# A change to a kernel

A Trainium2 kernel in raw Bass. Each change is traced through the code before it is run; then its result is given, and at the end why.

## The inputs

From the reference program:

~~~python
kernel_name = 'mk_seq_postln_d2_jaxref_r8_4c3368'
~~~

The reference program's inputs, by name, type and shape:

~~~text
L0_attn_x: float32 [4, 1024, 128]
L0_attn_w_qkv: float32 [8, 16, 48]
L0_attn_w_proj: float32 [8, 16, 16]
L0_attn_b_proj: float32 [128]
L0_ffn_W_router: float32 [128, 8]
L0_ffn_b_router: float32 [8]
L0_ffn_W1: float32 [8, 128, 512]
L0_ffn_b1: float32 [8, 512]
L0_ffn_W2: float32 [8, 512, 128]
L0_ffn_b2: float32 [8, 128]
L1_attn_a: float32 [128]
L1_attn_b: float32 [128]
L1_attn_out_w: float32 [128, 128]
L1_attn_out_b: float32 [128]
L1_attn_n1_w: float32 [128]
L1_attn_n2_w: float32 [128]
L1_attn_w1_w: float32 [512, 128]
L1_attn_w1_b: float32 [512]
L1_attn_w2_w: float32 [512, 128]
L1_attn_w2_b: float32 [512]
L1_attn_w3_w: float32 [128, 512]
L1_attn_w3_b: float32 [128]
L1_ffn_wqkv: float32 [2, 128, 1536]
L1_ffn_q_scale: float32 [2, 64]
L1_ffn_k_scale: float32 [2, 64]
L1_ffn_wo: float32 [2, 512, 128]
L1_ffn_ln_g: float32 [2, 128]
L1_ffn_ln_b: float32 [2, 128]
L1_ffn_w1: float32 [2, 128, 682]
L1_ffn_b1: float32 [2, 682]
L1_ffn_w2: float32 [2, 341, 128]
L1_ffn_b2: float32 [2, 128]
~~~

## The kernel

This version passes the check below. Parts that the changes do not touch are left out, as marked.

~~~python
from contextlib import ExitStack
import numpy as np
import concourse.bass as bass
from concourse import mybir
ALU = mybir.AluOpType
ACT = mybir.ActivationFunctionType
AX = mybir.AxisListType
F32 = mybir.dt.float32
BF16 = mybir.dt.bfloat16
U32 = mybir.dt.uint32
P = 128
B, N, C = 4, 1024, 128
T = B * N
NT = T // P
NS = T // 512
TB = N // P
H0, D0, G0 = 16, 8, 8
HG = 4
NG = B * H0 // HG
# ... lines 20 to 23 left out
NE, FE = 8, 512
HE = FE // P
# ... lines 26 to 30 left out
DIMF = 341
# ... lines 32 to 36 left out
class Chain:
    def __init__(self, eng, sem, settled):
        self.settled = settled
        self.eng, self.sem, self.base, self.n, self.done = eng, sem, 0, 0, 0
    def loop(self, turn, per):
        self.done += self.n
        self.base, self.n, self.per = self.done + turn * per, 0, per
    def close(self, turns):
        assert self.n == self.per, (self.n, self.per)
        self.done += turns * self.per
        self.base, self.n = self.done, 0
    def link(self, ins, settle=False):
        self.n += 1
        ins.then_inc(self.sem, 1)
        self.eng.wait_ge(self.sem, self.base + self.n)
        if settle:
            self.settle()
    def settle(self):
        self.eng.nop().then_inc(self.settled, 1)
# ... lines 56 to 65 left out
def network_kernel(nc, d, out):
    ctx = ExitStack()
    with ctx:
# ... lines 69 to 72 left out
        def sb(name, shape, dt=F32, at=ctx):
            return at.enter_context(nc.sbuf_tensor(name, shape, dt))
        PS = ctx.enter_context(nc.psum_tensor("PS", [P, 8, 512], F32))
        parts_dram = nc.dram_tensor("parts_dram", [2, 3, B * P, N], BF16, kind="Internal").ap()
        max_dram = nc.dram_tensor("max_dram", [NBUF, 3, HG * N], BF16, kind="Internal").ap()
        x_tm = sb("x_tm", [P, NT, C])
        ident = sb("ident", [P, P])
        identb = sb("identb", [P, P], BF16)
        o_all = sb("o_all", [P, NG, 2, HG, HG * D0])
        neghalf = sb("neghalf", [P, 8])
        wq_bd = sb("wq_bd", [P, 3 * C])
        wp_bd = sb("wp_bd", [P, C])
        bp_row = sb("bp_row", [P, C])
        wr = sb("wr", [P, NE])
        br_row = sb("br_row", [P, NE])
        b2s = sb("b2s", [NE, C])
        iota8 = sb("iota8", [P, NE])
        cols1 = sb("cols1", [P, 4])
        a_tanh = sb("a_tanh", [P, 1])
        b1c = sb("b1c", [P, NE * HE])
        at = ExitStack()
        v_all = sb("v_all", [P, NG, TB, HG * D0], at=at)
        vaug = sb("vaug", [P, NBUF, TB, HG, 32], at=at)
        qst = sb("qst", [P, NBUF, HG, N], BF16, at=at)
        kst = sb("kst", [P, NBUF, HG, N], BF16, at=at)
        osb = sb("osb", [P, N], at=at)
# ... lines 99 to 104 left out
        xcm = sb("xcm", [P, T], at=pre)
        qk32 = sb("qk32", [P, 2, 2, N], at=pre)
        parts = sb("parts", [P, 2, 2, 3, N], BF16, at=pre)
        res = sb("res", [P, N], at=pre)
        pre.close()
        probs = sb("probs", [P, 2, HG, N], at=at)
        at.close()
        rt = ExitStack()
        x_cm = sb("x_cm", [P, T], at=rt)
# ... lines 114 to 119 stand in the diff
        y1 = sb("y1", [P, 2, 4, C], at=pj)
        xs = sb("xs", [P, 2, 4, C], at=pj)
        xc = sb("xc", [P, 2, 512], at=pj)
        st6 = sb("st6", [P, 2, 4, 6], at=pj)
        mv = sb("mv", [P, 2, 4, 2], at=pj)
        rstd = sb("rstd", [P, 2, 4], at=pj)
        lg = sb("lg", [P, 2, 4, NE], at=pj)
        v8 = sb("v8", [P, 2, 4, 8], at=pj)
        ix8 = sb("ix8", [P, 2, 4, 8], U32, at=pj)
        ixf = sb("ixf", [P, 2, 4, 2], at=pj)
        gap = sb("gap", [P, 2, 4], at=pj)
        e2 = sb("e2", [P, 2, 4], at=pj)
        wpair = sb("wpair", [P, 2, 3, 4], at=pj)
        hot = sb("hot", [P, 2, 2, 4, NE], at=pj)
# ... lines 134 to 140 stand in the diff
        ow = sb("ow", [P, C], at=dd)
        ob_row = sb("ob_row", [P, C], at=dd)
        w3b_row = sb("w3b_row", [P, C], at=dd)
        wu = sb("wu", [P, HID1], at=dd)
        wg = sb("wg", [P, HID1], at=dd)
        w3 = sb("w3", [P, H1, C], at=dd)
        gu_b = sb("gu_b", [P, 2, H1], at=dd)
        yin = sb("yin", [P, 2, 4, C], at=dd)
        x2 = sb("x2", [P, 2, 4, C], at=dd)
        x3 = sb("x3", [P, 2, 4, C], at=dd)
        xr = sb("xr", [P, 2, 4, C], at=dd)
# ... lines 152 to 155 left out
        u_cm = sb("u_cm", [P, N], at=dd)
        y_cm = sb("y_cm", [P, N], at=dd)
        sg = sb("sg", [P, 2, 512], at=dd)
        hm = sb("hm", [P, H1, 512], at=dd)
        dd.close()
        lo = ExitStack()
        x5 = sb("x5", [P, NT, C], at=lo)
        h_all = sb("h_all", [P, B, N + 1], at=lo)
        n_all = o_all[:].rearrange("p g a t c -> p (g a t c)")
        wl = sb("wl", [P, L2, 3 * INNER], at=lo)
        wo = sb("wo", [P, L2, PAIRS, C], at=lo)
        ff1 = sb("ff1", [P, L2, 2, HF * P], at=lo)
        ff2 = sb("ff2", [P, L2, HF, C], at=lo)
        ffb1 = sb("ffb1", [P, L2, 2, HF], at=lo)
        ffb2 = sb("ffb2", [P, L2, C], at=lo)
# ... lines 171 to 175 left out
        yl = sb("yl", [P, 2, 4, C], at=lo)
# ... lines 177 to 210 left out
        (st_ready, exp_done, av_done, o_evac, ring_ready, ring_used, maxsplit, max_stored, out_norm) = \
            sems("st_ready exp_done av_done o_evac ring_ready ring_used maxsplit max_stored out_norm")
        attn_done = sem("attn_done")
        (ost_ready, oT_done, ocm_ready, proj_done, sum_ready, var_ready, rstd_ready, x1_ready, x1T_done) = \
            sems("ost_ready oT_done ocm_ready proj_done sum_ready var_ready rstd_ready x1_ready x1T_done")
        (xc_ready, route_done, gap_ready, e2_ready, wts_ready, wT_done, wT_ready, b2_done, acc_ready) = \
            sems("xc_ready route_done gap_ready e2_ready wts_ready wT_done wT_ready b2_done acc_ready")
        (cm_ready, experts_loaded, out_stored) = \
            sems("cm_ready experts_loaded out_stored")
# ... lines 220 to 248 left out
        RING, VALUES = 5, 3
# ... lines 250 to 263 left out
        def attention_bodies(eng, body):
# ... lines 265 to 268 left out
            with eng.Fori(0, NFULL // NBUF) as it:
                three(it)
            for g in range(NFULL, NG):
                body(g // NBUF, g % NBUF, ring_base(g), ring_base(g) % 3, g + 1 < NG, g + 2 < NG)
        def norm_stats(dve, ch, src, st, mvx, h, ready, square=None):
            for t in range(4):
                ins = dve.bn_stats(st[:, h, t, :], src[:, t, :])
            ch.link(ins, settle=True)
            for t in range(4):
                ins = dve.bn_aggr(mvx[:, h, t, :], st[:, h, t, :])
            if square is not None:
                ch.link(ins)
                ch.link(dve.tensor_tensor(square[:, h, :], mvx[:, h, :, 0], mvx[:, h, :, 0], ALU.mult))
                ins = dve.tensor_tensor(mvx[:, h, :, 1], mvx[:, h, :, 1], square[:, h, :], ALU.add)
            ins.then_inc(ready, 1)
        def rstds(pool, ch, pairs, base, ready, done, mvx, r):
            def pair(i):
                ch.loop(i, 2)
                for h in range(2):
                    pool.wait_ge(ready, base + i * 2 + h + 1)
                    ch.settle()
                    ch.link(pool.tensor_scalar(r[:, h, :], mvx[:, h, :, 1], EPS, None, ALU.add))
                    pool.tensor_tensor(r[:, h, :], r[:, h, :], neghalf[:, 0:4], ALU.pow).then_inc(done, 1)
            with pool.Fori(0, pairs) as i:
                pair(i)
            ch.close(pairs)
        def turn4(pe, bank, src, done):
            for t in range(4):
                mm = pe.transpose(PS[:, bank, t * P:(t + 1) * P], src(t), ident[:])
            mm.then_inc(done, 1)
        def four(bank):
# ... lines 300 to 305 stand in the diff
            with eng.Fori(0, NT // 4 - 2) as it:
                if ch is not None:
                    ch.loop(it, 4 * per)
                for r in range(4):
                    step(it * 4 + (4 + r), r, True, True, True)
            if ch is not None:
                ch.close(NT // 4 - 2)
            for i in range(NT - 4, NT + 2):
                step(i, i % 4, i < NT, i <= NT, True)
        def settle(eng):
            eng.nop().then_inc(act_settled, 1)
        def wait(eng, what, value):
            if not isinstance(value, int) or value > 0:
                eng.wait_ge(what, value)
        block = ctx.enter_context(nc.Block())
        @block.sync
        def _(sp):
            for b in range(B):
                sp.dma_start(xcm[:, b * N:(b + 1) * N], d["x_cm"][:, b * N:(b + 1) * N]).then_inc(xcm_loaded[b], 16)
                if b == 0:
                    sp.wait_ge(blocks_zeroed, 2)
                    for g in range(G0):
                        c = C // G0
# ... lines 329 to 332 left out
            sp.dma_start(x_tm[:], d["x_tm"]).then_inc(x_loaded, 16)
            sp.dma_start(bp_row[:], d["b_proj"].partition_broadcast(P)).then_inc(weights_loaded, 16)
# ... lines 335 to 339 left out
            sp.dma_start(iota8[:], d["iota8"].partition_broadcast(P)).then_inc(weights_loaded, 16)
# ... lines 341 to 375 left out
            sp.wait_ge(out_norm, 2 * NG + 1)
# ... lines 377 to 379 left out
            sp.wait_ge(moe_added, NS * NE + 2)
# ... lines 381 to 390 left out
            sp.dma_start(out, x_tm[:]).then_inc(out_stored, 16)
            sp.wait_ge(out_stored, 16)
        @block.gpsimd
        def _(pool):
# ... lines 395 to 410 left out
            PERB = 2
            with pool.Fori(0, B) as b:
                ch.loop(b, PERB)
                for h in range(2):
# ... lines 415 to 417 left out
                    pool.tensor_tensor(rstd[:, h, :], rstd[:, h, :], neghalf[:, 0:4], ALU.pow)\
                        .then_inc(rstd_ready, 1)
# ... lines 420 to 425 left out
            for l in range(L2):
                def step(i, r, proj, scores, output):
                    n, u = l * NT + i, r % 2
                    if proj:
                        pool.wait_ge(qpart_ready, n + 1)
                        wait(pool, qT_done, n)
                        pool.tensor_tensor(qkr[:, 0, :], prod[:, 0, 0, :], prod[:, 0, 1, :], ALU.add).then_inc(q_rot, 1)
# ... lines 433 to 439 left out
                        wait(pool, wexp_done, (n - 1) * H2)
# ... lines 441 to 443 left out
                        wait(pool, kT_done, n)
# ... lines 445 to 452 left out
        def _(act):
            for credit in (o_evac, h_ready):
                act.nop().then_inc(credit, 1)
            for b in range(B):
# ... lines 457 to 460 left out
                act.activation(qk32[:, p2, 0, :], PS[:, 0:2, :].rearrange("p a b -> p (a b)"), ACT.Copy,
                               scale=float(D0) ** -0.5).then_inc(q_evac, 1)
                act.wait_ge(k_done, b + 1)
                act.activation(qk32[:, p2, 1, :], PS[:, 2:4, :].rearrange("p a b -> p (a b)"), ACT.Copy)\
                   .then_inc(k_evac, 1)
                act.wait_ge(v_done, b + 1)
                for t in range(2):
                    act.activation(
                        v_all[:, b * HG:(b + 1) * HG, 4 * t:4 * t + 4, :].rearrange("p g t c -> p t g c"),
                        PS[:, 4 + t, :].rearrange("p (t g c) -> p t g c", t=4, g=HG), ACT.Copy)\
# ... lines 471 to 484 left out
            def body(it, u, used, phase, nxt, aft):
                g = it * NBUF + u
                for kt in range(1, TB):
                    exps(it, u, kt)
                if nxt:
                    exps(*later(it, u, 1), 0)
                act.wait_ge(av_done, g * (2 * TB) + 2 * TB + 1)
                act.wait_ge(out_norm, g * 2 + 1)
                for t in range(2):
# ... lines 494 to 525 stand in the diff
                for h in range(2):
                    act.wait_ge(z_ready, b * 2 + 1)
                    settle(act)
                    act.activation(yin[:, h, :, :], x_tm[:, bass.ds(b * TB + h * 4, 4), :], ACT.Copy)\
                       .then_inc(yin_ready, 1)
            with act.Fori(0, NS) as i:
                for t in range(H1):
                    act.wait_ge(g_done, i * H1 + t + 1)
                    act.wait_ge(gate_done, i * H1 + t + 1)
                    act.activation(sg[:, t % 2, :], PS[:, t % 2, :], ACT.Silu, bias=gu_b[:, 1, t:t + 1])\
                       .then_inc(silu_done, 1)
            act.wait_ge(z_added, NS + 1)
            def to_shifted(b, h, base):
                act.wait_ge(xlT_done, base + b * 2 + h + 1 + 1)
                settle(act)
                act.activation(h_all[0:64, b, h * 512:h * 512 + 512], PS[0:64, 4 * h, :], ACT.Copy)
                act.activation(h_all[64:P, b, h * 512 + 1:h * 512 + 513], PS[64:P, 4 * h, :], ACT.Copy)\
                   .then_inc(h_ready, 1)
            with act.Fori(0, B) as b:
                for h in range(2):
                    act.wait_ge(xlT_done, b * 2 + 1)
                    settle(act)
                    act.activation(yl[:, h, :, :], x_tm[:, bass.ds(b * TB + h * 4, 4), :], ACT.Copy)\
# ... lines 549 to 552 left out
            def keep_tile(i, u):
                at = (i % TB) * P
                act.activation(hs[:, u, :], h_all[:, i // TB, bass.ds(at, P)], ACT.Copy).then_inc(hs_ready, 1)
            for l in range(L2):
                act.wait_ge(h_ready, (2 * l + 1) * NS + 1)
                def step(i, r, proj, scores, output):
                    n, u = l * NT + i, r % 2
                    if scores:
                        act.wait_ge(qT_done, n)
                        wait(act, sc_done, 2 * (n - 1))
# ... lines 563 to 567 left out
                    if proj:
                        wait(act, ssq_ready, 2 * n)
# ... lines 570 to 573 left out
                        wait(act, pv_done, 4 * (n - 2))
                        act.activation(vring[:, r, :], PS[:, 2, :], ACT.Copy).then_inc(v_kept, 1)
                        if not (isinstance(i, int) and i == NT - 1):
                            keep_tile(i + 1, 1 - u)
                    if output:
                        act.wait_ge(pT_done, 4 * (n - 2) + 1)
                        wait(act, pv_done, 4 * (n - 2) - 1)
                        act.activation(pT[:, 0, :, :, :].rearrange("p a b c -> p (a b c)"), PS[:, 5, :], ACT.Copy)\
                           .then_inc(pTa_ready, 1)
                    for c in range(2):
                        if scores:
                            j = n - 1
                            act.wait_ge(max_ready, 2 * j + c + 1)
                            if c == 0:
                                wait(act, pT_done, 4 * (j - 1))
# ... lines 589 to 593 left out
                        if output and c == 0:
                            act.wait_ge(pv_done, 4 * (n - 2) + 4)
                            wait(act, wo_done, n - 2)
# ... lines 597 to 635 left out
        def _(pe):
# ... lines 637 to 640 left out
            for b in range(B):
                pe.wait_ge(xcm_loaded[b], 16)
                for w, (done, evac) in enumerate(((q_done, q_evac), (k_done, k_evac))):
                    if b:
                        pe.wait_ge(evac, b)
                    for t in range(2):
                        mm = pe.matmul(PS[:, 2 * w + t, :], wq_bd[:, w * C:(w + 1) * C],
                                       xcm[:, b * N + 512 * t:b * N + 512 * t + 512], start=True, stop=True)
                    mm.then_inc(done, 1)
                if b:
                    pe.wait_ge(v_evac, 2 * b)
                for t in range(TB):
                    mm = pe.matmul(PS[:, 4 + t // 4, (t % 4) * P:(t % 4 + 1) * P],
                                   xcm[:, b * N + t * P:b * N + (t + 1) * P], wq_bd[:, 2 * C:3 * C],
                                   start=True, stop=True)
                mm.then_inc(v_done, 1)
# ... lines 657 to 685 left out
            def value_unit(it, u, kt, half):
# ... lines 687 to 692 left out
                for h in range(HG):
                    mm = pe.matmul(PS[32 * h:32 * h + 32, VALUES + half, :], vaug[:, u, kt, h, :],
                                   probs[:, kt % 2, h, 512 * half:512 * half + 512],
                                   start=(kt == 0), stop=(kt == TB - 1))
                mm.then_inc(av_done, 1)
            def out_turn(it, u, half):
                pe.wait_ge(o_evac, (it * NBUF + u) * 2 + half + 1 + 1)
                bank = ring_slot()
                for t in range(4):
                    mm = pe.transpose(PS[:, bank, t * P:(t + 1) * P],
                                      osb[:, 512 * half + t * P:512 * half + (t + 1) * P], ident[:])
                mm.then_inc(ring_ready, 1)
# ... lines 705 to 711 left out
            def body(it, u, used, phase, nxt, aft):
# ... lines 713 to 721 left out
                    for i in range(2 * HG):
                        for x in units[i:i + 1]:
                            max_unit(*x)
                        if kt < TB:
                            score_unit(it, u, kt, i)
                        elif nxt:
                            score_unit(*later(it, u, 1), 0, i)
                        if i % HG == HG - 1:
                            value_unit(it, u, kt - 1, i // HG)
# ... lines 731 to 775 stand in the diff
                        pe.matmul(PS[:, t, :], w1s[:, e, t * P:(t + 1) * P], x_cm[:, bass.ds(i * 512, 512)],
                                  start=True, stop=True).then_inc(up_done, 1)
                def down(e):
                    m = i * NE + e
                    pe.wait_ge(relu_done, m * HE + 2 * HE)
                    pe.wait_ge(moe_added, m + 1)
                    for t in range(4):
                        for k in range(HE):
                            mm = pe.matmul(PS[:, 4 + e % 2, t * P:(t + 1) * P], hid[:, e % 2, k, t * P:(t + 1) * P],
                                           w2s[:, e, k, :], start=(k == 0), stop=(k == HE - 1))
                    mm.then_inc(down_done, 1)
                up(0)
# ... lines 788 to 794 stand in the diff
                    pe.wait_ge(xr_ready, b * 4 + h + 1)
                    turn4(pe, 4 * h, lambda t: xr[:, h, t, :], xrT_done)
                pe.wait_ge(scanned, b + 1)
                for h in range(2):
                    for t in range(4):
                        mm = pe.matmul(PS[:, 4 * h + 1, t * P:(t + 1) * P], y_cm[:, h * 512 + t * P:h * 512 + (t + 1) * P],
                                       ow[:], start=True, stop=True)
                    mm.then_inc(ssm_done, 1)
                for h in range(2):
                    pe.wait_ge(xr_ready, b * 4 + 2 + h + 1)
                    turn4(pe, 4 * h + 2, lambda t: xr[:, h, t, :], xrT2_done)
# ... lines 806 to 808 left out
            with pe.Fori(0, NS) as i:
                for t in range(H1):
                    pe.wait_ge(gate_done, i * H1 + t + 1)
                    for w, done, bank in ((wg, g_done, 0), (wu, u_done, 2)):
                        pe.matmul(PS[:, bank + t % 2, :], w[:, t * P:(t + 1) * P], x_n[:, bass.ds(i * 512, 512)],
                                  start=True, stop=True).then_inc(done, 1)
                pe.wait_ge(gate_done, i * H1 + H1 + 2)
                wait(pe, z_added, i + 1)
                for t in range(4):
                    for k in range(H1):
                        mm = pe.matmul(PS[:, 4, t * P:(t + 1) * P], hm[:, k, t * P:(t + 1) * P], w3[:, k, :],
                                       start=(k == 0), stop=(k == H1 - 1))
                mm.then_inc(mlp_done, 1)
            pe.wait_ge(late_loaded, 16 * 10)
            def turned_inputs(src, ready, base):
                with pe.Fori(0, B) as b:
                    for h in range(2):
                        pe.wait_ge(ready, base + b * 2 + h + 1)
                        wait(pe, h_ready, base + b * 2 + 1)
                        turn4(pe, 4 * h, lambda t: src[:, h, t, :], xlT_done)
            turned_inputs(xl, xl_ready, 0)
            pe.wait_ge(h_ready, NS + 1)
            for l in range(L2):
                def step(i, r, proj, scores, output):
                    n, u = l * NT + i, r % 2
                    j, m, w = n - 1, n - 2, 1 - u
                    if scores:
                        pe.wait_ge(q_rot, j + 1)
                        wait(pe, pTd_ready, 3 * m - 1)
                        turn4(pe, 5, lambda c: qkr[:, 0, c * P:(c + 1) * P], qT_done)
                        pe.wait_ge(k_rot, j + 1)
                        wait(pe, pTd_ready, 3 * m)
                        turn4(pe, 6, lambda c: qkr[:, 1, c * P:(c + 1) * P], kT_done)
                    if proj:
                        pe.wait_ge(hs_ready, n + 1)
                        for k, (done, free) in enumerate(((qp_done, qpart_ready), (kp_done, kpart_ready),
                                                          (vp_done, v_kept))):
                            wait(pe, free, n)
                            if k == 0:
                                wait(pe, sq_ready, 2 * n)
                            pe.matmul(PS[:, k, :], hs[:, u, :], wl[:, l, k * INNER:(k + 1) * INNER],
                                      start=True, stop=True).then_inc(done, 1)
                    def half_scores(c):
                        pe.wait_ge(qz_ready, j + 1)
                        pe.wait_ge(kwin_ready, j + 1)
                        wait(pe, wexp_done, H2 * j + 4 * c)
                        for h in range(4 * c, 4 * c + 4):
                            to = PS[:, 3 + h % 4 // 2, (h % 2) * 192:(h % 2) * 192 + 192]
                            pe.matmul(to, identb[:], mask[:, (i - 1) % TB, :], start=True, stop=False)
                            mm = pe.matmul(to, qz[:, h // 2, h % 2, :], kwin[:, w, h // 2, 64:256],
                                           start=False, stop=True)
                        mm.then_inc(sc_done, 1)
# ... lines 861 to 873 left out
                    def values(c):
                        if c == 0:
                            pe.wait_ge(v_kept, m + 1)
                            wait(pe, xw_ready, m)
# ... lines 878 to 880 left out
                        for chunk in range(2):
                            v = vring[:, (r + 1 + chunk) % 4, :]
                            for k in range(2):
                                h = 2 * c + k
                                mm = pe.matmul(PS[64 * k:64 * k + 64, 7, c * P:(c + 1) * P], v[:, h * DH:(h + 1) * DH],
                                               pT[:, c % 2, k, chunk, :], start=(chunk == 0), stop=(chunk == 1))
                        mm.then_inc(pv_done, 1)
# ... lines 888 to 901 left out
                    if output:
                        pe.wait_ge(oTs_ready, m + 1)
                        for c in range(PAIRS):
                            mm = pe.matmul(PS[:, 7, 0:C], oT[:, c, :], wo[:, l, c, :], start=(c == 0),
                                           stop=(c == PAIRS - 1))
                        mm.then_inc(wo_done, 1)
# ... lines 908 to 921 left out
                with pe.Fori(0, NS) as i:
# ... lines 923 to 929 left out
                    wait(pe, ff_added, l * NS + i + 1)
                    for t in range(4):
                        for k in range(HF):
                            mm = pe.matmul(PS[:, 4, t * P:(t + 1) * P], hf[:, k, t * P:(t + 1) * P], ff2[:, l, k, :],
                                           start=(k == 0), stop=(k == HF - 1))
                    mm.then_inc(ff_done, 1)
# ... lines 936 to 939 left out
        def _(dve):
# ... lines 941 to 956 left out
            def fill_v(g, u):
                src = v_all[:, g, :, :].rearrange("p t (h c) -> p t h c", h=HG)
                dve.tensor_scalar(vaug[:, u, :, :, 0:D0], src, 1.0, None, ALU.mult).then_inc(vaug_ready, 1)
# ... lines 960 to 967 left out
            def split_max(it, u, used):
# ... lines 969 to 971 left out
                dve.tensor_scalar(mneg[:, 1, :], mneg[:, 0, :], -1.0, None, ALU.mult).then_inc(maxsplit, 1)
# ... lines 973 to 991 left out
            def body(it, u, used, phase, nxt, aft):
# ... lines 993 to 997 left out
                for n, (what, i) in enumerate(ring_uses(nxt, aft, True)):
                    bank = ring_bank(phase + n)
                    if what in ("next", "after"):
# ... lines 1001 to 1005 left out
                    elif what == "out":
                        ps = PS[:, bank, :].rearrange("p (t h c) -> p t h c", t=4, h=HG)
                        dve.wait_ge(ring_ready, used + n + 1)
                        ch.link(dve.reciprocal(orec[:, i, :, :, :], ps[:, :, :, D0:D0 + 1]))
                        dve.tensor_tensor(o_all[:, g, i, :, :].rearrange("p t (h c) -> p t h c", h=HG),
                                          ps[:, :, :, 0:D0], orec[:, i, :, :, :].broadcast_to([P, 4, HG, D0]), ALU.mult)\
                           .then_inc(ring_used, 1)
                        dve.nop().then_inc(out_norm, 1)
            def body_chained(it, u, used, phase, nxt, aft):
                if not isinstance(it, int):
                    if u == 0:
                        ch.loop(it, NBUF * 3)
                elif u == NFULL % NBUF and it == NFULL // NBUF:
                    ch.close(NFULL // NBUF)
# ... lines 1020 to 1053 stand in the diff
                    ch.link(ins)
                    dve.tensor_tensor(gap[:, h, :], v8[:, h, :, 1], v8[:, h, :, 0], ALU.subtract).then_inc(gap_ready, 1)
                    for t in range(4):
# ... lines 1057 to 1086 stand in the diff
                    dve.wait_ge(moe_added, m + 2)
                    for t in range(4):
                        x = x_tm[:, i * 4 + t, :]
                        ins = dve.scalar_tensor_tensor(out=x, in0=PS[:, 4 + e % 2, t * P:(t + 1) * P],
# ... lines 1091 to 1096 stand in the diff
                ch.loop(b, 23)
                for h in range(2):
                    dve.wait_ge(yin_ready, b * 2 + h + 1)
                    norm_stats(dve, ch, yin[:, h, :, :], st6d, mvd, h, var2_ready)
                for h in range(2):
                    dve.wait_ge(rstd2_ready, b * 6 + h + 1)
                    for t in range(4):
                        ins = dve.tensor_scalar(x2[:, h, t, :], yin[:, h, t, :], mvd[:, h, t, 0:1],
                                                rsd[:, h, t:t + 1], ALU.subtract, ALU.mult)
                    ch.link(ins)
                    norm_stats(dve, ch, x2[:, h, :, :], st6d, mvd, h, var2_ready, sqd)
                for h in range(2):
                    dve.wait_ge(rstd2_ready, b * 6 + 2 + h + 1)
                    for t in range(4):
                        ins = dve.tensor_scalar(xr[:, h, t, :], x2[:, h, t, :], rsd[:, h, t:t + 1], None, ALU.mult)
                    ins.then_inc(xr_ready, 1)
                for h in range(2):
                    dve.wait_ge(xrT_done, b * 2 + h + 1)
                    ins = dve.tensor_scalar(u_cm[:, h * 512:h * 512 + 512], PS[:, 4 * h, :], cols1[:, 2:3], cols1[:, 1:2],
                                            ALU.mult, ALU.mult)
                ch.link(ins)
                dve.tensor_tensor_scan(y_cm[:], a_tanh[:].broadcast_to([P, N]), u_cm[:], 0.0, ALU.mult, ALU.add)\
                   .then_inc(scanned, 1)
                for h in range(2):
                    dve.wait_ge(ssm_done, b * 2 + h + 1)
                    ch.link(dve.tensor_tensor(x3[:, h, :, :], four(4 * h + 1), x2[:, h, :, :], ALU.add))
                    ch.link(dve.tensor_tensor(x3[:, h, :, :], x3[:, h, :, :], every4(ob_row[:]), ALU.add))
                    norm_stats(dve, ch, x3[:, h, :, :], st6d, mvd, h, var2_ready, sqd)
                for h in range(2):
                    dve.wait_ge(rstd2_ready, b * 6 + 4 + h + 1)
                    for t in range(4):
                        ins = dve.tensor_scalar(xr[:, h, t, :], x3[:, h, t, :], rsd[:, h, t:t + 1], None, ALU.mult)
                    ins.then_inc(xr_ready, 1)
                for h in range(2):
                    ch.link(dve.tensor_tensor(x2[:, h, :, :], x2[:, h, :, :], x3[:, h, :, :], ALU.add))
                    dve.tensor_tensor(x_tm[:, bass.ds(b * TB + h * 4, 4), :], x2[:, h, :, :], every4(w3b_row[:]), ALU.add)\
                       .then_inc(z_ready, 1)
                for h in range(2):
                    dve.wait_ge(xrT2_done, b * 2 + h + 1)
                    dve.tensor_scalar(x_n[:, bass.ds(b * N + h * 512, 512)], PS[:, 4 * h + 2, :], cols1[:, 3:4], None,
                                      ALU.mult).then_inc(xn_ready, 1)
# ... lines 1138 to 1140 left out
            with dve.Fori(0, NS) as i:
                for t in range(H1):
# ... lines 1143 to 1145 left out
                    dve.scalar_tensor_tensor(out=hm[:, t, :], in0=PS[:, 2 + t % 2, :], scalar=gu_b[:, 0, t:t + 1],
                                             in1=sg[:, t % 2, :], op0=ALU.add, op1=ALU.mult).then_inc(gate_done, 1)
                dve.wait_ge(mlp_done, i + 2)
                x = x_tm[:, bass.ds(i * 4, 4), :]
                dve.tensor_tensor(x, four(4), x, ALU.add).then_inc(z_added, 1)
# ... lines 1151 to 1172 left out
            for l in range(L2):
                for k in range(2):
                    qs = qks[:, l, k, :]
                    ins = dve.tensor_tensor(rotl[:, 2 * k, :, :], rot[:, 2 * k, :, :],
                                            qs.unsqueeze(1).broadcast_to([P, TB, DH]), ALU.mult)
                    for a, b2 in ((0, 32), (32, 0)):
                        ins = dve.tensor_tensor(rotl[:, 2 * k + 1, :, a:a + 32], rot[:, 2 * k + 1, :, a:a + 32],
                                                qs[:, b2:b2 + 32].unsqueeze(1).broadcast_to([P, TB, 32]), ALU.mult)
                ch.link(ins)
                def step(i, r, proj, scores, output):
                    n, u = l * NT + i, r % 2
                    j, m, w = n - 1, n - 2, 1 - u
                    def parts(k, ready, rotated):
                        dve.wait_ge(sq_ready, 2 * n + k + 1)
                        wait(dve, rotated, n)
# ... lines 1188 to 1191 left out
                        for to, of in ((0, 32), (32, 0)):
                            ins = dve.tensor_tensor(b2[:, :, to:to + 32], src[:, :, of:of + 32],
# ... lines 1194 to 1196 left out
                    def turned_probs(c):
                        dve.wait_ge(pT_done, 4 * m + c + 1)
                        wait(dve, pv_done, 4 * m + c - 1)
# ... lines 1200 to 1217 left out
                    if scores:
                        dve.wait_ge(kT_done, j + 1)
                        wait(dve, sc_done, 2 * j)
# ... lines 1221 to 1228 left out
                    if proj:
                        for k in range(2):
                            dve.tensor_reduce(ssq[:, u, k, :], sqb[:, k, :].rearrange("p (h c) -> p h c", h=H2),
                                              AX.X, ALU.add).then_inc(ssq_ready, 1)
# ... lines 1233 to 1240 left out
                    if output:
                        dve.wait_ge(wo_done, m + 1)
                        x = x_tm[:, i - 2, :]
                        dve.tensor_tensor(x, PS[:, 7, 0:C], x, ALU.add).then_inc(xw_ready, 1)
# ... lines 1245 to 1249 left out
                with dve.Fori(0, B) as b:
# ... lines 1251 to 1260 left out
                    for h in range(2):
                        dve.wait_ge(xrT_done, NS + l * NS + b * 2 + h + 1)
                        dve.tensor_scalar(n_all[:, bass.ds(b * N + h * 512, 512)], PS[:, 4 * h + 2, :],
                                          lgb[:, 0, l:l + 1], lgb[:, 1, l:l + 1], ALU.mult, ALU.add).then_inc(n_ready, 1)
# ... lines 1265 to 1267 left out
                with dve.Fori(0, NS) as i:
                    ch.loop(i, 1)
                    for t in range(HF):
# ... lines 1271 to 1273 left out
                        wait(dve, ff_done, l * NS + i + 1)
                        dve.scalar_tensor_tensor(out=hf[:, t, :], in0=PS[:, 5 + t, :], scalar=ffb1[:, l, 0, t:t + 1],
                                                 in1=sgf[:, t, :], op0=ALU.add, op1=ALU.mult).then_inc(fgate_done, 1)
# ... lines 1277 to 1279 left out
                    dve.tensor_tensor(x, x, every4(ffb2[:, l, :]), ALU.add).then_inc(ff_added, 1)
# ... lines 1281 to 1315 left out
    return mask, np.ascontiguousarray(rot.astype(f)), np.arange(NE, dtype=f)
# ... lines 1317 to 1321 left out
    d["iota8"] = nc.inline_tensor(iota, name="expert_numbers")[:]
    network_kernel(nc, d, out)
def layout(i):
    hid = DIMF
# ... lines 1326 to 1369 left out
~~~

## The check

Each version is built for the chip and then run in the instruction-level simulator with its race detector on. The run must end, and the outputs must be finite and agree with the reference within bounds. A version can fail by a data race, a semaphore race, a deadlock, NaN or inf, wrong values, a read of memory that it has not written, or a refusal by the build. The simulator fills memory that was never written with NaN and refuses most reads of bytes that still belong to an earlier tile. The race detector takes semaphore waits and drains, with what follows from them, as order. Queue order serves between TensorE's matmuls and transposes, except in the row-tile case below; on another engine it does not order a compute instruction's write after an earlier compute instruction's read, whatever the distance. It also counts as data races, when nothing orders them, two engines on one PSUM bank and 32-partition quadrant, reads included; two matmuls from different row tiles of one tiling mode into one bank and quadrant; and two Pool instructions in which different Q7 cores both read or both write the same 16 partitions, the cores being counted from each operand's start partition. A wait on an engine's compute instruction covers its earlier compute instructions. Most reads of SBUF or PSUM bytes last written under another tensor's name are refused, padding included.

## Change 1, to the kernel above

~~~diff
--- before.py
+++ after.py
@@ -114,6 +114,7 @@
         w_all = sb("w_all", [P, NT, NE], at=rt)
         w1s = sb("w1s", [P, NE, FE], at=rt)
         w2s = sb("w2s", [P, NE, HE, C], at=rt)
+        hid = sb("hid", [P, 2, HE, 512], at=rt)
         pj = ExitStack()
         ost = sb("ost", [P, 2, 4, C], at=pj)
         ocm = sb("ocm", [P, 2, 512], at=pj)
@@ -134,7 +135,6 @@
         wts = sb("wts", [P, 2, 4, NE], at=pj)
         wT = sb("wT", [NE, 2, 512], at=pj)
         pj.close()
-        hid = sb("hid", [P, 2, HE, 512], at=rt)
         rt.close()
         dd = ExitStack()
         x_n = sb("x_n", [P, T], at=dd)
@@ -300,6 +300,18 @@
             return PS[:, bank, :].rearrange("p (t c) -> p t c", t=4)
         def every4(row):
             return row.unsqueeze(1).broadcast_to([P, 4, C])
+        STEPS, TURNS, PRODUCTS = 6, 6, 7
+        def expert_tiles(eng, tile, ch=None, per=0):
+            def both(b, last):
+                tile(b, 0, (b, 1))
+                tile(b, 1, None if last else (b + 1, 0))
+            with eng.Fori(0, B - 1) as b:
+                if ch is not None:
+                    ch.loop(b, 2 * per)
+                both(b, False)
+            if ch is not None:
+                ch.close(B - 1)
+            both(B - 1, True)
         def tile_steps(eng, step, ch=None, per=0):
             for i in range(4):
                 step(i, i, True, i >= 1, i >= 2)
@@ -494,32 +506,36 @@
                     act.activation(osb[:, 512 * t:512 * t + 512], PS[:, VALUES + t, :], ACT.Copy)\
                        .then_inc(o_evac, 1)
             attention_bodies(act, body)
-            with act.Fori(0, B) as b:
-                for h in range(2):
-                    act.wait_ge(oT_done, b * 2 + h + 1)
-                    act.activation(ocm[:, h, :], PS[:, 4 * h, :], ACT.Copy).then_inc(ocm_ready, 1)
-                for h in range(2):
-                    act.wait_ge(x1T_done, b * 2 + h + 1)
-                    act.activation(xc[:, h, :], PS[:, 4 * h + 2, :], ACT.Copy).then_inc(xc_ready, 1)
-                for h in range(2):
-                    act.activation(x_cm[:, bass.ds(b * N + h * 512, 512)], PS[:, 4 * h + 2, :], ACT.Copy)\
+            def prepare(k, b, h):
+                n = b * 2 + h
+                if k == 0:
+                    act.wait_ge(oT_done, n + 1)
+                    act.activation(ocm[:, h, :], PS[:, TURNS, :], ACT.Copy).then_inc(ocm_ready, 1)
+                if k == 2:
+                    act.wait_ge(x1T_done, n + 1)
+                    act.activation(xc[:, h, :], PS[:, TURNS, :], ACT.Copy).then_inc(xc_ready, 1)
+                    act.activation(x_cm[:, bass.ds(b * N + h * 512, 512)], PS[:, TURNS, :], ACT.Copy)\
                        .then_inc(cm_ready, 1)
-                for h in range(2):
-                    act.wait_ge(gap_ready, b * 2 + h + 1)
+                if k == 3:
+                    act.wait_ge(gap_ready, n + 1)
                     act.activation(e2[:, h, :], gap[:, h, :], ACT.Exp).then_inc(e2_ready, 1)
-                for h in range(2):
-                    act.wait_ge(wT_done, b * 2 + h + 1)
-                    act.activation(wT[:, h, :], PS[0:NE, 4 * h, :], ACT.Copy).then_inc(wT_ready, 1)
+                if k == 4:
+                    act.wait_ge(wT_done, n + 1)
+                    act.activation(wT[:, h, :], PS[0:NE, TURNS, :], ACT.Copy).then_inc(wT_ready, 1)
+            for k in range(STEPS):
+                prepare(k, 0, 0)
             act.nop().then_inc(relu_done, HE)
-            act.wait_ge(acc_ready, NS)
-            with act.Fori(0, NS) as i:
+            def experts(b, h, after):
                 for e in range(NE):
-                    m = i * NE + e
+                    m = (b * 2 + h) * NE + e
                     act.wait_ge(down_done, m + 1)
                     for t in range(HE):
                         act.wait_ge(up_done, m * HE + t + 1)
                         act.activation(hid[:, e % 2, t, :], PS[:, t, :], ACT.Relu,
                                        bias=b1c[:, e * HE + t:e * HE + t + 1]).then_inc(relu_done, 1)
+                    if after is not None and e:
+                        prepare(e - 1, *after)
+            expert_tiles(act, experts)
             act.wait_ge(moe_added, NS * NE + 2)
             act.activation(a_tanh[:], cols1[:, 0:1], ACT.Tanh).then_inc(tanh_ready, 1)
             with act.Fori(0, B) as b:
@@ -731,45 +747,46 @@
                 for half in range(2):
                     out_turn(it, u, half)
             attention_bodies(pe, body)
-            with pe.Fori(0, B) as b:
-                for h in range(2):
-                    pe.wait_ge(ost_ready, b * 2 + h + 1)
-                    for t in range(4):
-                        mm = pe.transpose(PS[:, 4 * h, t * P:(t + 1) * P], ost[:, h, t, :], ident[:])
-                    mm.then_inc(oT_done, 1)
-                for h in range(2):
-                    pe.wait_ge(ocm_ready, b * 2 + h + 1)
-                    for t in range(4):
-                        mm = pe.matmul(PS[:, 4 * h + 1, t * P:(t + 1) * P], ocm[:, h, t * P:(t + 1) * P],
+            def prepare(k, b, h):
+                n = b * 2 + h
+                if k == 0:
+                    pe.wait_ge(ost_ready, n + 1)
+                    turn4(pe, TURNS, lambda t: ost[:, h, t, :], oT_done)
+                if k == 1:
+                    pe.wait_ge(ocm_ready, n + 1)
+                    wait(pe, acc_ready, n)
+                    for t in range(4):
+                        mm = pe.matmul(PS[:, PRODUCTS, t * P:(t + 1) * P], ocm[:, h, t * P:(t + 1) * P],
                                        wp_bd[:], start=True, stop=True)
                     mm.then_inc(proj_done, 1)
-                for h in range(2):
-                    pe.wait_ge(x1_ready, b * 2 + h + 1)
-                    for t in range(4):
-                        mm = pe.transpose(PS[:, 4 * h + 2, t * P:(t + 1) * P], xs[:, h, t, :], ident[:])
-                    mm.then_inc(x1T_done, 1)
-                for h in range(2):
-                    pe.wait_ge(xc_ready, b * 2 + h + 1)
-                    for t in range(4):
-                        mm = pe.matmul(PS[:, 4 * h + 3, t * NE:(t + 1) * NE], xc[:, h, t * P:(t + 1) * P],
+                if k == 2:
+                    pe.wait_ge(x1_ready, n + 1)
+                    turn4(pe, TURNS, lambda t: xs[:, h, t, :], x1T_done)
+                if k == 3:
+                    pe.wait_ge(xc_ready, n + 1)
+                    for t in range(4):
+                        mm = pe.matmul(PS[:, PRODUCTS, t * NE:(t + 1) * NE], xc[:, h, t * P:(t + 1) * P],
                                        wr[:], start=True, stop=True)
                     mm.then_inc(route_done, 1)
-                for h in range(2):
-                    pe.wait_ge(wts_ready, b * 2 + h + 1)
-                    for t in range(4):
-                        mm = pe.transpose(PS[0:NE, 4 * h, t * P:(t + 1) * P], wts[:, h, t, :], ident[:])
+                if k == 4:
+                    pe.wait_ge(wts_ready, n + 1)
+                    pe.wait_ge(cm_ready, n + 1)
+                    for t in range(4):
+                        mm = pe.transpose(PS[0:NE, TURNS, t * P:(t + 1) * P], wts[:, h, t, :], ident[:])
                     mm.then_inc(wT_done, 1)
-                for h in range(2):
-                    pe.wait_ge(wT_ready, b * 2 + h + 1)
-                    for t in range(4):
-                        mm = pe.matmul(PS[:, 4 * h + 1, t * P:(t + 1) * P], wT[:, h, t * P:(t + 1) * P],
+                if k == 5:
+                    pe.wait_ge(wT_ready, n + 1)
+                    for t in range(4):
+                        mm = pe.matmul(PS[:, PRODUCTS, t * P:(t + 1) * P], wT[:, h, t * P:(t + 1) * P],
                                        b2s[:], start=True, stop=True)
                     mm.then_inc(b2_done, 1)
-                pe.wait_ge(acc_ready, b * 2 + 2)
-                pe.wait_ge(cm_ready, b * 2 + 2)
+            pe.wait_ge(out_norm, 2 * NG + 1)
+            for k in range(STEPS):
+                prepare(k, 0, 0)
             pe.nop().then_inc(down_done, 2)
             pe.wait_ge(experts_loaded, 16 * 2 * NE)
-            with pe.Fori(0, NS) as i:
+            def experts(b, h, after):
+                i = b * 2 + h
                 def up(e):
                     for t in range(HE):
                         pe.wait_ge(relu_done, (i * NE + e) * HE + t + 1)
@@ -788,7 +805,10 @@
                 for e in range(1, NE):
                     up(e)
                     down(e - 1)
+                    if after is not None:
+                        prepare(e - 1, *after)
                 down(NE - 1)
+            expert_tiles(pe, experts)
             pe.wait_ge(mid_loaded, 16 * 7)
             with pe.Fori(0, B) as b:
                 for h in range(2):
@@ -1020,34 +1040,31 @@
                 body(it, u, used, phase, nxt, aft)
             attention_bodies(dve, body_chained)
             dve.wait_ge(x_loaded, 16)
-            PERB = 2 * (3 + 4 + 6)
-            with dve.Fori(0, B) as b:
-                ch.loop(b, PERB)
-                for h in range(2):
+            def prepare(k, b, h):
+                n = b * 2 + h
+                if k == 0:
                     src = o_all[:, bass.ds(b * HG, HG), h, :, :].rearrange("p g t c -> p t g c")
                     dve.tensor_scalar(ost[:, h, :, :].rearrange("p t (g c) -> p t g c", g=HG), src, 1.0, None,
                                       ALU.mult).then_inc(ost_ready, 1)
-                for h in range(2):
-                    dve.wait_ge(proj_done, b * 2 + h + 1)
-                    ch.link(dve.tensor_tensor(y1[:, h, :, :], PS[:, 4 * h + 1, :].rearrange("p (t c) -> p t c", t=4),
-                                              x_tm[:, bass.ds(b * TB + h * 4, 4), :], ALU.add))
-                    ch.link(dve.tensor_tensor(y1[:, h, :, :], y1[:, h, :, :],
-                                              bp_row[:].unsqueeze(1).broadcast_to([P, 4, C]), ALU.add))
+                if k == 1:
+                    dve.wait_ge(proj_done, n + 1)
+                    ch.link(dve.tensor_tensor(y1[:, h, :, :], four(PRODUCTS), x_tm[:, bass.ds(b * TB + h * 4, 4), :],
+                                              ALU.add))
+                    ch.link(dve.tensor_tensor(y1[:, h, :, :], y1[:, h, :, :], every4(bp_row[:]), ALU.add))
                     for t in range(4):
                         ins = dve.bn_stats(st6[:, h, t, :], y1[:, h, t, :])
                     ch.link(ins, settle=True)
                     for t in range(4):
                         ins = dve.bn_aggr(mv[:, h, t, :], st6[:, h, t, :])
                     ins.then_inc(var_ready, 1)
-                for h in range(2):
-                    dve.wait_ge(rstd_ready, b * 2 + h + 1)
+                    dve.wait_ge(rstd_ready, n + 1)
                     for t in range(4):
                         ins = dve.tensor_scalar(xs[:, h, t, :], y1[:, h, t, :], mv[:, h, t, 0:1],
                                                 rstd[:, h, t:t + 1], ALU.subtract, ALU.mult)
                     ins.then_inc(x1_ready, 1)
-                for h in range(2):
-                    dve.wait_ge(route_done, b * 2 + h + 1)
-                    ch.link(dve.tensor_tensor(lg[:, h, :, :], PS[:, 4 * h + 3, 0:4 * NE].rearrange("p (t e) -> p t e", t=4),
+                if k == 3:
+                    dve.wait_ge(route_done, n + 1)
+                    ch.link(dve.tensor_tensor(lg[:, h, :, :], PS[:, PRODUCTS, 0:4 * NE].rearrange("p (t e) -> p t e", t=4),
                                               br_row[:].unsqueeze(1).broadcast_to([P, 4, NE]), ALU.add), settle=True)
                     for t in range(4):
                         ins = dve.max(v8[:, h, t, :], lg[:, h, t, :])
@@ -1057,30 +1074,30 @@
                         ins = dve.max_index(ix8[:, h, t, :], v8[:, h, t, :], lg[:, h, t, :])
                     ch.link(ins)
                     ch.link(dve.tensor_copy(ixf[:, h, :, :], ix8[:, h, :, 0:2]))
-                for h in range(2):
-                    dve.wait_ge(e2_ready, b * 2 + h + 1)
+                    dve.wait_ge(e2_ready, n + 1)
                     ch.link(dve.tensor_scalar(wpair[:, h, 2, :], e2[:, h, :], 1.0, None, ALU.add))
                     ch.link(dve.reciprocal(wpair[:, h, 0, :], wpair[:, h, 2, :]))
                     ch.link(dve.tensor_tensor(wpair[:, h, 1, :], wpair[:, h, 0, :], e2[:, h, :], ALU.mult))
-                    for k in range(2):
-                        ins = dve.tensor_tensor(hot[:, h, k, :, :], iota8[:].unsqueeze(1).broadcast_to([P, 4, NE]),
-                                                ixf[:, h, :, k:k + 1].broadcast_to([P, 4, NE]), ALU.is_equal)
+                    for j in range(2):
+                        ins = dve.tensor_tensor(hot[:, h, j, :, :], iota8[:].unsqueeze(1).broadcast_to([P, 4, NE]),
+                                                ixf[:, h, :, j:j + 1].broadcast_to([P, 4, NE]), ALU.is_equal)
                     ch.link(ins)
-                    for k in range(2):
-                        ins = dve.tensor_tensor(hot[:, h, k, :, :], hot[:, h, k, :, :],
-                                                wpair[:, h, k, :].unsqueeze(2).broadcast_to([P, 4, NE]), ALU.mult)
+                    for j in range(2):
+                        ins = dve.tensor_tensor(hot[:, h, j, :, :], hot[:, h, j, :, :],
+                                                wpair[:, h, j, :].unsqueeze(2).broadcast_to([P, 4, NE]), ALU.mult)
                     ch.link(ins)
                     ch.link(dve.tensor_tensor(wts[:, h, :, :], hot[:, h, 0, :, :], hot[:, h, 1, :, :], ALU.add))
                     dve.tensor_copy(w_all[:, bass.ds(b * TB + h * 4, 4), :], wts[:, h, :, :]).then_inc(wts_ready, 1)
-                for h in range(2):
-                    dve.wait_ge(b2_done, b * 2 + h + 1)
-                    dve.tensor_tensor(x_tm[:, bass.ds(b * TB + h * 4, 4), :],
-                                      PS[:, 4 * h + 1, :].rearrange("p (t c) -> p t c", t=4), xs[:, h, :, :], ALU.add)\
+                if k == 5:
+                    dve.wait_ge(b2_done, n + 1)
+                    dve.tensor_tensor(x_tm[:, bass.ds(b * TB + h * 4, 4), :], four(PRODUCTS), xs[:, h, :, :], ALU.add)\
                        .then_inc(acc_ready, 1)
-                dve.wait_ge(acc_ready, b * 2 + 2)
-            ch.close(B)
+            PREP_LINKS = 3 + 4 + 6
+            for k in range(STEPS):
+                prepare(k, 0, 0)
             dve.nop().then_inc(moe_added, 2)
-            with dve.Fori(0, NS) as i:
+            def experts(b, h, after):
+                i = b * 2 + h
                 for e in range(NE):
                     m = i * NE + e
                     dve.wait_ge(down_done, m + 3)
@@ -1091,6 +1108,9 @@
                                                        scalar=w_all[:, i * 4 + t, e:e + 1], in1=x,
                                                        op0=ALU.mult, op1=ALU.add)
                     ins.then_inc(moe_added, 1)
+                    if after is not None:
+                        prepare(e, *after)
+            expert_tiles(dve, experts, ch, PREP_LINKS)
             dve.wait_ge(mid_loaded, 16 * 7)
             dve.wait_ge(tanh_ready, 1)
             with dve.Fori(0, B) as b:
~~~

### Trace

1. The hunks in order:
- `hid` (2·4·512·4 = 16 KiB) moves ahead of the `pj` tensors; `pj` moves up 16 KiB and no longer shares bytes with `hid`.
- `STEPS, TURNS, PRODUCTS = 6, 6, 7` and `expert_tiles` are added.
- ACT: the preparation loop becomes `prepare(k, b, h)`. It reads bank 6, calls run inside `experts`, and the `acc_ready` wait is gone.
- PE: the same split, with transposes in bank 6 and products in bank 7. It adds waits on `acc_ready, n`, `cm_ready, n + 1` and `out_norm`; the old `acc_ready` and `cm_ready` waits at the end of each b go.
- PE's expert loop calls `prepare(e - 1, *after)`.
- DVE: the same split, with banks read at 7. `dve.wait_ge(acc_ready, b * 2 + 2)` and `ch.close(B)` go. Its expert loop calls `prepare(e, *after)`, with `ch` counted by `PREP_LINKS`.

2. Space and placement. `rt` holds 16+1+16+16+16 = 65 KiB and `pj` about 26 KiB. The kept tensors are near 55 KiB, mostly `x_tm` at 16 and `o_all` at 32. The sum is far below the limit. The new `pj` bytes lie over attention buffers. `ost` is the first write there, and DVE issues it after its last wait on `ring_ready`, which PE raises after all scores, values and `osb` transposes. `y1` and the later tensors come after `proj_done`, which PE raises after waiting on `ost_ready`, an increment that covers DVE's last attention reads. The one gap would be DVE's last `orec` read under `ost`. With `v_all` at 32 KiB and `vaug`, `qst`, `kst` and `osb` ahead of the unprinted lines 99 to 104, `ost` at 65 to 69 KiB falls inside the earlier buffers for two or three slots. NBUF itself is in omitted lines.

3. Tile coverage. `prepare(k, 0, 0)` prepares tile 0. Trip b=0 runs tile 0 with after (0,1), then tile 1 with (1,0). Trip b=2 ends with (3,0). The tail runs tile 6 with (3,1) and tile 7 with None. That gives eight tiles, each prepared once. Pool still counts n = 0..7 in the same order.

4. Chain count. k=1 makes 3 links: two adds and `bn_stats`. k=3 makes `lg`, max, `max_index` and `ixf` = 4, then `wpair` three times, `hot` twice and `wts` = 6. The sum is 13 = `PREP_LINKS`. One trip has two prepares, 26 = `2 * per`, so `assert self.n == self.per` holds. The 13 links before the loop enter through `self.done += self.n`, and the 13 of the tail enter at the later `ch.loop(b, 23)`.

5. Can the three engines block one another? Take tile 0, m = e.
- PE e=1: `up(1)` needs relu of 0 (`relu_done` 5..8). `down(0)` needs 8 and `moe_added` 1. Prepare 0 needs `ost_ready` 2, from DVE after add 0, which needs only `down(0)`.
- ACT e=1: relu 1, then `oT_done`, which PE gives with no further relu.
- PE e=2: `down(1)`, then `ocm_ready` from ACT e=1. DVE e=1 gets `proj_done`, then `rstd_ready` from Pool.
- PE e=3: `down(2)` needs `moe_added` 3, which is add 0. Prepare 2 needs `x1_ready` from DVE e=1. ACT e=3 then gets `x1T_done`.
- PE e=4: `down(3)`, then `route_done`. DVE e=3 gives `gap_ready`. ACT e=4 needs `up(4)`, already issued, and gives `e2_ready`.
- PE e=5: `up(5)` needs relu 4, which ACT does before its prepare. Prepare 4 needs `wts_ready`.
- PE e=6: `wT_ready` from ACT e=5; DVE e=5 takes `b2_done`.
- e=7 is empty on all three. `down(7)` needs `moe_added` 8, which is add 5. No cycle exists.

6. Bank 6. oT(n) is read into `ocm`, and PE waits `ocm_ready` at k=1 before x1T at k=2. x1T is read twice; the last read raises `cm_ready`, awaited at k=4 before wT. The wT read raises `wT_ready`, awaited at k=5 before the next tile's oT. On first use, DVE's ring read is covered by PE's wait on `ost_ready`. Closed.

7. Bank 7. proj(n) is read into `y1`; `x1_ready` comes later on DVE and is awaited before the router's product. The `lg` read is covered by `wts_ready` at k=4, before b2. The b2 read raises `acc_ready`, and proj(n) waits `acc_ready, n`. For n=0 the wait is skipped, and `ost_ready` covers the attention read. Expert banks 0 to 5 are disjoint from 6 and 7.

8. Half buffers reused at n+2. DVE read `xs[:, h]` in the accumulation of n; its rewrite follows `proj_done` of n+2, behind `acc_ready` ≥ n+2. `ost`, `ocm`, `xc`, `wT` and `wts` were read by PE, whose later increments their writers await. Pool writes `rstd[:, h]` after `var_ready` n+3, later on DVE than its `xs` operation of n. `x_cm` of tile n is covered for `up` by `cm_ready, n + 1` at k=4. Middle case n=4: prepared in tile 3 with `acc_ready` ≥ 4, consistent.

9. `x_tm`. Prepare touches rows 4(n)..4n+3, while experts add to tile n-1, so the rows are disjoint. For tile 1, DVE's add m=8 waits `moe_added, m + 2` = 10. That increment belongs to add 7, later than the accumulation of k=5, so it covers it.

10. Tile 0 is different. The accumulation into `x_tm[:, 0:4]` raises `acc_ready` 1. Then `dve.nop().then_inc(moe_added, 2)` follows with no wait, as the old `dve.wait_ge(acc_ready, b * 2 + 2)` is removed. Add 0 waits `down_done` 3 and `moe_added` 2, the latter met by the nop. PE's wait on `acc_ready` ≥ 1 comes only after `down(0)`. Is the write ordered before the read? The Trainium skill's PSUM page says a nop's increment may fire while an earlier engine instruction is in flight, so on the chip this is no completion signal. The check's rule is that a wait on an engine's compute instruction covers its earlier compute instructions, and the nop stands after the accumulation in DVE's queue. Under that rule add 0 is ordered. In time, `down(0)` also needs `relu_done` 8 and sixteen matmuls after the nop, so the values should be complete. This stays the one thin place.

11. The read of `w_all` for tile 0 does not lean on the nop. `tensor_copy` raises `wts_ready`; PE awaits it, and DVE then awaits `b2_done`.

12. Later stages. The `dd` loads wait `moe_added, NS * NE + 2` = 66, the last add. That follows all `down` reads of `hid` and `w2s`, and all prepares. The new indices, such as `(b * 2 + h) * 4 + t`, are plain affine forms, and integers in the tail match uses such as `x_tm[:, i - 2, :]`.

13. Weighing: waits, counts, banks and placement close. The riskiest access is add 0's read of `x_tm`, closed by `moe_added` ≥ 2 on the nop under the check's rule. If that rule excludes sequencer nops, a data race would come first. The forecast is a pass.

Verdict before the run: it passes the check (chance of passing: 73 in 100).

### Result

The version failed with a data race.

~~~text
RaceCondition: Single-core race (core 0)
READ(x_tm) without proper synchronization with prior op WRITE(x_tm) which is DVE instruction #1284, but this READ is only synchronized with DVE instructions through #1283.
Prior Instruction I-13899 : DVE TensorTensor wait:S[b2_done]>=1 out=[dt.float32@x_tm_set:[[4096, 128], [1, 512]]] in=[dt.float32@PS_set+3584:[[4096, 128], [1, 512]], dt.float32@xs_set:[[1024, 128], [1, 512]]] op=AluOpType.add  update:S[acc_ready]++1
Current Instruction I-13924 : DVE TensorScalarPtr out=[dt.float32@x_tm_set:R[DVE_tmp_13922][[4096, 128], [1, 128]]] in=[dt.float32@PS_set+2048:[[4096, 128], [1, 128]], dt.float32@w_all_set:R[DVE_tmp_13929][[256, 128], [1, 1]], dt.float32@x_tm_set:R[DVE_tmp_13922][[4096, 128], [1, 128]]] op0=AluOpType.mult reverse0=False op1=AluOpType.add reverse1=False apply_transpose=False is_tensor_scalar_addr=False is_scalar_tensor_tensor=True is_tensor_tensor_scan=False negate_second_output=False 
~~~

## Trying a fix

Step 10 found it: I-13899 is tile 0's accumulation (`acc_ready`), write #1284; I-13924, add 0, is synchronized only through #1283. The `moe_added` nop proves no completion. The removed DVE `acc_ready` wait must return before that nop; later tiles follow a `moe_added` increment attached to an add.

~~~diff
--- before.py
+++ after.py
@@ -1096,4 +1096,5 @@
             for k in range(STEPS):
                 prepare(k, 0, 0)
+            dve.wait_ge(acc_ready, 1)
             dve.nop().then_inc(moe_added, 2)
             def experts(b, h, after):
~~~

Before the nop DVE has issued only tile 0's accumulation on `acc_ready`, so the value 1 proves that write landed before add 0. PE already supplies `b2_done` before its expert loop, so the wait adds no cycle and changes no count. Later tiles are covered by `moe_added`, at `m + 2`. The remaining risk is a second race, in the reused halves, the moved `hid` or left-out lines. Chance of passing: 84 in 100.

The patched version passed the check.

The run confirms that waiting for `acc_ready` 1 ahead of the nop orders add 0; the patched version was not run on a chip. The patch cures the fault. It gives up a possible overlap: `down(0)`'s `moe_added` 1 now waits for tile 0's accumulation. "must return before that nop" is too strong: a wait after the nop and ahead of add 0 would also do. So would a wait by PE on `acc_ready` 1 ahead of `down(0)`, since add 0 waits for `down_done` 3.

## Why change 1 failed

The deciding rule comes from the message and the Trainium skill's PSUM page: a sequencer nop's increment does not complete the engine instructions before it. Before the change, DVE's own wait on `acc_ready` closed each turn of the preparation loop, and PE and ACT also waited on it before the experts.

On the chip the edge is missing too: the skill's Vector page says DRAIN does not make a same-engine read-after-write safe. Sixteen `down(0)` matmuls lie between, so stale data is improbable in time, but nothing guarantees it; not run.

The trace in hindsight. Step 10 went wrong. It found the exact pair and the removed wait, and cited the skill on nops, then closed with "Under that rule add 0 is ordered". It assumed without checking that "a wait on an engine's compute instruction covers its earlier compute instructions" extends to a nop, which runs on the sequencer. The kernel before the change did not rest on the nop: with PE waiting on `acc_ready` before its expert loop, `down_done` 3 carried the order as well as DVE's own wait. Step 10 named the removed DVE wait and saw that PE's wait now comes after `down(0)`, but did not weigh that this breaks the second path too. Its timing remark is no order for a race detector. Step 13 named this race as the alternative, yet ranked it below a pass.

Step 2 has two sizes wrong: `o_all` is 16·2·4·32·4 = 16 KiB and `v_all` is 16·8·32·4 = 16 KiB, not 32 each; the printed kept tensors then come to about 36 KiB, not near 55, and the space still suffices. `v_all`, `vaug`, `qst`, `kst` and `osb` then take 20 + 20·NBUF KiB, which is 60 for two slots, so `ost` at 65 to 69 KiB falls inside them for three slots but not for two. The `orec` question rests on the unprinted layout; the patched version passed, so the check found no race there. Steps 4 and 7 hold: the chain counts and the order on bank 7 needed no change.

To carry over. When a loop is split and its closing wait on DVE's own semaphore is dropped, find for the last write before the next stage an increment on that write, or on a later DVE instruction that the engine itself completes, that the reader waits for directly or through another engine. A nop's increment after the write counts only if a wait that covers the write, or an explicit drain of the engine after the write, stands before the nop.
